# A change to a kernel

A Trainium2 kernel in Tile. Each change is traced through the code before it is run; then its result is given, and at the end why.

## The inputs

From the reference program:

~~~python
kernel_name = 'mk_seq_preln_d1_jaxref_r4_f6ece6'
~~~

The reference program's inputs, by name, type and shape:

~~~text
L0_attn_x: float32 [2, 2048, 256]
L0_attn_W1q: float32 [256, 256]
L0_attn_b1q: float32 [256]
L0_attn_W2q: float32 [256, 256]
L0_attn_b2q: float32 [256]
L0_attn_W1k: float32 [256, 256]
L0_attn_b1k: float32 [256]
L0_attn_W2k: float32 [256, 256]
L0_attn_b2k: float32 [256]
L0_attn_W1v: float32 [256, 256]
L0_attn_b1v: float32 [256]
L0_attn_W2v: float32 [256, 256]
L0_attn_b2v: float32 [256]
L0_attn_ln_w: float32 [256]
L0_attn_ln_b: float32 [256]
L0_ffn_tile_sigs: float32 [8, 32]
L0_ffn_W: float32 [8, 256, 256]
L0_ffn_b: float32 [8, 256]
~~~

## The kernel

This version passes the check below. Parts that the changes do not touch are left out, as marked.

~~~python
from contextlib import ExitStack
import numpy as np
import concourse.bass as bass
import concourse.tile as tile
from concourse import mybir
from concourse.bass import ds
from concourse._compat import with_exitstack
F32 = mybir.dt.float32
FR = mybir.dt.float32r
I32 = mybir.dt.int32
BF = mybir.dt.bfloat16
AF = mybir.ActivationFunctionType
ALU = mybir.AluOpType
AX = mybir.AxisListType
PSUM = bass.MemoryType.PSUM
DRAM = bass.MemoryType.DRAM
P = 128
B_, T, D = 2, 2048, 256
NT = T // P
NE = 8
NPOS = 32
GT = 4
GW = GT * P
# ... lines 24 to 32 stand in the diff
OOB = 1 << 20
PH_TILES = (17, 25, 30, 32)
PH_LAG = (10, 10, 6, 0)
PH_SPAN = (0.9, 0.9, 0.9, 1.0)
NPH = len(PH_TILES)
NBLK = B_ * NT + NE - 1
# ... lines 39 to 45 stand in the diff
    def __init__(self, alloc, tag, bufs):
        self.alloc, self.tag, self.bufs = alloc, tag, bufs
        self.t, self.touch, self.wr, self.rd = None, [], [], []
    def __getitem__(self, i):
        return self.t[i]
    def part(self, k):
        return (self, k)
class Op:
    def __init__(self, **kw):
# ... lines 55 to 63 stand in the diff
                if k is None or kk is None or k == kk:
                    deps[id(p)] = p
            b.rd.append((o, k))
            b.touch.append(o)
        for b, k in [x if isinstance(x, tuple) else (x, None) for x in w]:
            for p, kk in b.wr + b.rd:
                if p is not o and (k is None or kk is None or k == kk):
                    deps[id(p)] = p
            b.wr.append((o, k))
            b.touch.append(o)
            o.w.append(b)
        for p in after:
            deps[id(p)] = p
        o.deps = list(deps.values())
        for p in o.deps:
            p.users.append(o)
        self.ops.append(o)
        return o
    def pe(self, cost, fn, r=(), w=(), **kw):
        o = self.op("PE", cost, fn, r, w, T=self.clock, **kw)
        self.clock += cost
        return o
    def wanted(self):
# ... lines 87 to 97 stand in the diff
                o.ls = min(o.ls, o.est + o.slack)
    def run(self):
        self.wanted()
# ... lines 101 to 113 stand in the diff
            for e in engs:
                cs = []
                for o in avail[e]:
                    t = max(o.rdy, free[e])
                    for b in o.w:
                        if b.t is None:
                            h = hist.setdefault(b.tag, [])
                            if len(h) >= b.bufs:
                                old = h[-b.bufs]
                                for u in old.touch:
                                    if u.end is None:
                                        t = None
                                        break
# ... lines 127 to 132 stand in the diff
                    continue
                t0 = min(c[0] for c in cs)
                o = min((c[1] for c in cs if c[0] <= t0 + 0.01), key=lambda o: o.ls)
# ... lines 136 to 161 stand in the diff
            if o.T is not None:
                drift = t - o.T
            done += 1
            for u in o.users:
# ... lines 166 to 174 stand in the diff
    pool = ctx.enter_context(tc.tile_pool(name="pool", bufs=1))
    ps = ctx.enter_context(tc.tile_pool(name="ps", bufs=5, space=PSUM))
    pso = ctx.enter_context(tc.tile_pool(name="pso", bufs=2, space=PSUM))
    pss = ctx.enter_context(tc.tile_pool(name="pss", bufs=1, space=PSUM))
    dram = ctx.enter_context(tc.tile_pool(name="dram", bufs=1, space=DRAM))
    ncnt = [0]
    def t_(shape, dt, tag, bufs=1, pl=None):
        ncnt[0] += 1
        return (pl or pool).tile(shape, dt, tag=tag, name=f"{tag}_{ncnt[0]}", bufs=bufs)
    def mm_ps():
        return t_([P, 512], F32, "mm", 5, ps)
# ... lines 186 to 190 left out
        lo_eng.tensor_tensor(lo, src, hi, op=ALU.subtract)
# ... lines 192 to 195 left out
    cs = t_([P, C_W], F32, "cs")
    ident = cs[:, C_ID : C_ID + P]
    maskT = cs[:, C_MASK : C_MASK + P]
    bc = t_([P, 10], F32, "bc")
    rows_bc = t_([P, 3, D], F32, "rbc")
    bvc, lnw, lnb = rows_bc[:, 0, :], rows_bc[:, 1, :], rows_bc[:, 2, :]
    plan = Plan()
    SYNC = mybir.DependencyInfo(mybir.DependencyClass.Sync, mybir.DependencyReason.DATA)
    def B(shape, dt, tag, bufs=1, pl=None):
        return Buf(lambda: t_(shape, dt, tag, bufs, pl), tag, bufs)
    def mmB():
        return Buf(mm_ps, "mm", 5)
    def vec(cost, fn, r=(), w=(), **k):
        return plan.op("DVE", cost, fn, r, w, **k)
    def act(cost, fn, r=(), w=(), **k):
        return plan.op("ACT", cost, fn, r, w, **k)
    def gp(cost, fn, r=(), w=(), **k):
        return plan.op("POOL", cost, fn, r, w, **k)
# ... lines 214 to 219 stand in the diff
            nc.tensor.matmul(po, a, b_, start=i == 0, stop=i == len(seq) - 1)
    wst, wh, wl = {}, {}, {}
    def load_w(m, eng="SP", **k):
        wst[m] = B([P, 2, D], F32, "y", 4)
        e = nc.sync if eng == "SP" else nc.scalar
        load(256, lambda: e.dma_start(wst[m].t, wmlp[m].rearrange("(k p) n -> p k n", p=P)), w=[wst[m]], eng=eng, **k)
    def split_w(m):
# ... lines 227 to 233 stand in the diff
        vec(0.075, lambda: nc.vector.bn_aggr(mv.t[:, i, :], st.t), [st], [mv.part(k)], **kw)
    def rstd_of(mv, n, i0=0, k=None, **kw):
        r = B([P, n], F32, f"rstd{n}", 4)
        v = B([P, n], F32, f"veps{n}", 4)
        vec(0.07, lambda: nc.vector.tensor_scalar_add(v.t, mv.t[:, i0 : i0 + n, 1], EPS), [mv.part(k)], [v], **kw)
        gp(
            0.464 if n == 1 else 0.96,
            lambda: nc.gpsimd.tensor_tensor(r.t, v.t, half.to_broadcast([P, n]), op=ALU.pow),
            [v],
            [r],
# ... lines 244 to 253 stand in the diff
            sl = slice(i * GT // parts, (i + 1) * GT // parts)
            load(
                512 / parts,
                lambda sl=sl: nc.sync.dma_start(xt.t[:, sl, :], src[:, sl, :]),
                w=[xt.part(i if parts > 1 else None)],
                **k,
            )
    def ln1(g, own=False, parts=1):
        d = G[g]
        for c in range(GT):
            xp = d["x"].part(c * parts // GT if parts > 1 else None)
# ... lines 265 to 294 stand in the diff
            d["pT"] = [mmB() for _ in range(2)]
        pT = d["pT"]
        def f():
            for c in chunks:
                for k in range(2):
                    nc.tensor.transpose(
                        pT[k].t[:, c * P : (c + 1) * P], d["xn"][c].t[:, k * P : (k + 1) * P], ident
                    )
        pe(0.115 * 2 * len(chunks), f, [d["xn"][c] for c in chunks] + [csa], [b.part(chunks[0]) for b in pT])
        if chunks[-1] == GT - 1:
            d["xh"], d["xl"] = [], []
            for k in range(2):
# ... lines 307 to 318 stand in the diff
        return [b.t for b in bs]
    def u_L1(g, m, o):
        d = G[g]
        pm = mmB()
        osl = slice(o * P, (o + 1) * P)
        def f():
            w_h, w_l = wh[m].t, wl[m].t
            mm6(
                pm.t, [w_h[:, k, osl] for k in range(2)], [w_l[:, k, osl] for k in range(2)], aps(d["xh"]), aps(d["xl"])
            )
        pe(1.31, f, [wh[m], wl[m]] + d["xh"] + d["xl"], [pm])
        h = B([P, GW], FR, "hh", 4)
        l = B([P, GW], FR, "hl", 4)
        h32 = B([P, GW], F32, "f32", F32BUFS)
        act(0.571, lambda: nc.scalar.activation(h.t, pm.t, AF.Gelu, bias=bc[:, 2 * m + o : 2 * m + o + 1]), [pm, bcb], [h])
# ... lines 334 to 340 stand in the diff
        d = G[g]
        pm = mmB()
        osl = slice(o * P, (o + 1) * P)
        hh, hl = d[("hh", m - 3)], d[("hl", m - 3)]
        def f():
            w_h, w_l = wh[m].t, wl[m].t
            mm6(pm.t, [w_h[:, k, osl] for k in range(2)], [w_l[:, k, osl] for k in range(2)], aps(hh), aps(hl))
        pe(1.29, f, [wh[m], wl[m]] + hh + hl, [pm])
# ... lines 349 to 356 left out
    def u_KT(g, cp):
        d = G[g]
        pm = mmB()
        def f():
            for j in range(2):
                c = cp * 2 + j
                for k in range(2):
                    nc.tensor.transpose(
                        pm.t[:, j * D + k * P : j * D + (k + 1) * P], d["k"][k].t[:, c * P : (c + 1) * P], ident
                    )
        pe(0.43, f, d["k"] + [csa], [pm])
        h = B([P, 2 * D], FR if AR else F32, "kt", 4 if not AR else KBUFS)
        act(0.48, lambda: nc.scalar.copy(h.t, pm.t), [pm], [h])
# ... lines 370 to 382 stand in the diff
        pm = mmB()
        def f():
            for c in range(GT):
                csl = slice(c * P, (c + 1) * P)
                for k in range(2):
                    nc.tensor.matmul(
                        pm.t[:, csl], d["k"][k].t[:, csl], d["q"][k].t[:, csl], start=k == 0, stop=k == 1
# ... lines 390 to 402 stand in the diff
        else:
            d["s"] = [s32]
    def u_V(g, cp):
        d = G[g]
        pm = mmB()
        hh, hl = d[("hh", 2)], d[("hl", 2)]
        def f():
            for j in range(2):
                csl = slice((cp * 2 + j) * P, (cp * 2 + j + 1) * P)
                mm6(
                    pm.t[:, j * D : (j + 1) * D],
                    [b.t[:, csl] for b in hh],
                    [b.t[:, csl] for b in hl],
                    [wh[5].t[:, k, :] for k in range(2)],
                    [wl[5].t[:, k, :] for k in range(2)],
                )
# ... lines 419 to 444 left out
        def f():
            if AR:
                (sh, sl), (vh, vl) = d["s"][0], d["v"][c // 2]
                j = c % 2
                seq = [(sh, vh), (sl, vh), (sh, vl)]
                seq = [(a.t[:, c, :], b_.t[:, j, :]) for a, b_ in seq]
            else:
                seq = [(d["s"][0].t[:, c, :], d["v"][c // 2].t[:, c % 2, :])]
            if S:
                seq = [(d["q"][k].t[:, csl], S.t[:, k, :]) for k in range(2)] + seq
            for i, (a, b_) in enumerate(seq):
                nc.tensor.matmul(po.t, a, b_, start=i == 0, stop=i == len(seq) - 1)
# ... lines 457 to 459 left out
        post(dict(po=po, t=t, b=g // GB, g=g, c=c))
    def u_ST(g, c):
# ... lines 462 to 469 left out
        def f():
            for k in range(2):
                ksl = slice(j * D + k * P, j * D + (k + 1) * P)
                if AR:
                    kh, kl = d["kt"][c // 2], d["ktl"][c // 2]
                    vh, vl = d["v"][c // 2]
                    seq = [(kh, vh), (kl, vh), (kh, vl)]
                else:
                    seq = [(d["kt"][c // 2], d["v"][c // 2])]
                for i, (a, b_) in enumerate(seq):
                    nc.tensor.matmul(
                        sp_.t[:, k, :],
                        a.t[:, ksl],
                        b_.t[:, j, :],
                        start=t == 0 and k == 0 and i == 0,
                        stop=True,
                        skip_group_check=True,
                    )
        rd = [d["kt"][c // 2]] + ([d["ktl"][c // 2]] + list(d["v"][c // 2]) if AR else [d["v"][c // 2]])
        pe(0.66 if AR else 0.88, f, rd, [sp_])
        S = state["S"] = B([P, 2, D], F32, "S", 2)
        act(0.48, lambda: nc.scalar.copy(S.t, sp_.t), [sp_], [S])
# ... lines 492 to 498 stand in the diff
                out=bt.t,
                out_offset=None,
                in_=bffn,
                in_offset=bass.IndirectOffsetOnAxis(ap=R["ix"][:, t : t + 1], axis=0),
# ... lines 503 to 505 left out
            w=[bt],
            after=[R["idx_op"]],
            fixed=1.5,
            dma=0.37,
# ... lines 510 to 516 stand in the diff
    def post(p):
        po, g, c = p["po"], p["g"], p["c"]
        gt = p["b"] * NT + p["t"]
        sk = dict(slack=POST)
        mv = B([P, 1, 2], F32, "mvo", 3)
        stats(lambda: po.t, [po], mv, None, 0, **sk)
        r = rstd_of(mv, 1, **sk)
        u = B([P, D], F32, "u", 2)
        vec(
# ... lines 526 to 531 left out
        x1 = B([P, D], F32, "x1", 2)
        xb = G[g]["xb"][c]
        vec(
            0.396,
            lambda: nc.vector.scalar_tensor_tensor(x1.t, u.t, r.t[:, 0:1], xb.t, op0=ALU.mult, op1=ALU.add),
            [u, r, xb],
            [x1],
            **sk,
        )
# ... lines 541 to 547 stand in the diff
            lambda: nc.vector.tensor_copy(
                rw.t[:, 2 * D : RW].bitcast(I32), R["rid"].t[:, gt : gt + 1].to_broadcast([P, RW - 2 * D])
            ),
            [R["rid"]],
# ... lines 552 to 571 stand in the diff
        def f():
# ... lines 573 to 579 stand in the diff
            )
            tc.declare_no_dep(ii.ins, group="srt", reason="every row is written once")
            for q in range(ph):
                tc.declare_no_dep(ii.ins, group=f"ld{q}", reason="the blocks of an earlier part are full")
            tc.add_to_no_dep_group("srt", ii.ins)
            tc.add_to_no_dep_group(f"sc{ph}", ii.ins)
            srt_ins[ph].append(ii.ins.name)
        srt_ops[ph].append(gp(1.04, f, [row], after=[ready], fixed=1.5, dma=0.74, **k))
# ... lines 588 to 601 stand in the diff
        s4 = t_([P, 4, NE], F32, "s4")
        nc.vector.tensor_scalar(s1, sg, 0.0, None, op0=ALU.is_gt)
        nc.vector.tensor_scalar(s2, sg, 0.0, None, op0=ALU.is_lt)
        nc.vector.tensor_tensor(s1, s1, s2, op=ALU.subtract)
        nc.vector.tensor_tensor(
            s4,
            s1.unsqueeze(1).to_broadcast([P, 4, NE]),
            cs[:, C_DG : C_DG + 4].unsqueeze(2).to_broadcast([P, 4, NE]),
            op=ALU.mult,
        )
        R["s4"] = s4
    def u_route():
        for i in range(4):
            nc.tensor.matmul(
                R["pm"][:, i * 4 * NE : (i + 1) * 4 * NE],
                peb.t[:, i * P : (i + 1) * P],
                R["s4"].rearrange("p q e -> p (q e)"),
                start=True,
# ... lines 620 to 634 stand in the diff
            self(nc.vector.tensor_tensor, o, a, b, op=op)
        def red(self, o, i, op):
            self(nc.vector.tensor_reduce, o, i, axis=AX.X, op=op)
    def rt(shape, tag, dt=F32):
        return t_(shape, dt, "r_" + tag)
    def route_idx(pmb):
        sc, eq, oh = (rt([P, NT, NE], t) for t in ("sc", "eq", "oh"))
        first = vec(
# ... lines 643 to 648 left out
            slack=6.0,
# ... lines 650 to 661 left out
        ixi = rt([P, NT], "ixi", I32)
        v.copy(ixi, ix)
        R["oh"], R["ix"], R["sc"], R["eq"] = oh, ixi, sc, eq
        return v.last
    def u_rank():
        W_ = NT * NE
        ohf = R["oh"].rearrange("p t e -> p (t e)")
        nc.tensor.matmul(R["rp"][:, 0:W_], cs[:, C_TRI : C_TRI + P], ohf, start=True, stop=True)
        nc.tensor.matmul(R["rp"][:, W_ : 2 * W_], cs[:, C_ONE : C_ONE + P], ohf, start=True, stop=True)
# ... lines 671 to 686 stand in the diff
        src, dst = rk[:, 1], pa
        st = 1
        while st < NT:
            v.copy(dst[:, :st], src[:, :st])
            v.tt(dst[:, st:], src[:, st:], src[:, : NT - st], ALU.add)
            src, dst = dst, (pb if dst is pa else pa)
# ... lines 693 to 699 stand in the diff
        cn = rt([P, NPH, NE], "cn")
        for k, n in enumerate(PH_TILES):
            if n <= NT:
                v.copy(cn[:, k], pa[:, n - 1])
            else:
# ... lines 705 to 711 stand in the diff
            v.tt(
                ge[:, :, :w],
                cn[:, k].unsqueeze(2).to_broadcast([P, NE, w]),
                lim.unsqueeze(1).to_broadcast([P, NE, w]),
                ALU.is_ge if k < NPH - 1 else ALU.is_gt,
            )
            v.red(cb[:, k], ge[:, :, :w], ALU.add)
        nblk = cb[:, NPH - 1, :]
        ca, cc = rt([P, NPH, NE], "ca"), rt([P, NPH, NE], "cc")
        src, dst = cb, ca
        for st in (1, 2, 4):
            v.copy(dst[:, :, :st], src[:, :, :st])
            v.tt(dst[:, :, st:], src[:, :, st:], src[:, :, : NE - st], ALU.add)
            src, dst = dst, (cc if dst is ca else ca)
# ... lines 726 to 729 left out
        for k in range(NPH):
            t_k = tm[:, k, 1:]
            v.tt(t_k, ic[:, k], q9[:, k, 1:], ALU.subtract)
            v(nc.vector.tensor_scalar_min, t_k, t_k, float(PH_END[k + 1] - PH_END[k]))
            v.tt(q9[:, k + 1, 1:], q9[:, k, 1:], t_k, ALU.add)
        q = rt([P, NPH + 1, NE], "q")
        v.tt(q, q9[:, :, 1:], q9[:, :, :NE], ALU.subtract)
        off = rt([P, NPH, NE], "off")
        v.tt(off, tm[:, :, :NE], q[:, :NPH], ALU.subtract)
        v(nc.vector.tensor_scalar_mul, off, off, float(P))
        for k in range(1, NPH):
            v(nc.vector.tensor_scalar_add, off[:, k], off[:, k], float(P * PH_END[k]))
        thr = rt([P, NPH + 1, NE], "thr")
# ... lines 743 to 749 stand in the diff
            v.tt(lt, lt, cols(doff[:, k], N2), ALU.mult)
            v.tt(sl, sl, lt, ALU.add)
        for b_ in range(B_):
            v.tt(sl[:, b_ * NT : (b_ + 1) * NT], sl[:, b_ * NT : (b_ + 1) * NT], oh, ALU.mult)
        sf, si = rt([P, N2], "sf"), rt([P, N2], "si", I32)
# ... lines 755 to 760 stand in the diff
        v(nc.vector.tensor_scalar_mul, pd, nblk, float(P))
        v.tt(pd, pd, C, ALU.subtract)
        px = rt([P, NE + 1], "px")
        v(nc.vector.memset, px, 0.0)
        src, dst = pd, pn
        pq2 = rt([P, NE], "pq2")
        for st in (1, 2, 4):
            v.copy(dst[:, :st], src[:, :st])
            v.tt(dst[:, st:], src[:, st:], src[:, : NE - st], ALU.add)
            src, dst = dst, (pq2 if dst is pn else pn)
# ... lines 771 to 796 left out
        be, bi = rt([1, NBLK], "be"), rt([1, NBLK], "bi", I32)
        v.red(be, le, ALU.add)
        v(nc.vector.tensor_scalar, be, be, float(NE - 1), float(D), op0=ALU.min, op1=ALU.mult)
        v.copy(bi, be)
        R["be"], R["be_op"] = bi, v.last
    fh = B([P, 2, NE, D], FR, "fh")
    fl = B([P, 2, NE, D], FR, "fl")
    def ffn_weights(e, **k):
# ... lines 805 to 820 stand in the diff
                tc.declare_no_dep(ii.ins, group=f"sc{q}", reason="the blocks of this part are full")
            tc.add_to_no_dep_group(f"ld{ph}", ii.ins)
            for q in range(ph + 1):
                for i in srt_ins[q]:
                    tc.add_manual_dep(ii.ins, i, SYNC, reason="rows of the block")
        load(258 * n, fn, w=[bt], after=[o for q in range(ph + 1) for o in srt_ops[q]])
    def u_FT(f):
        F_load(f)
        n, bt = f["n"], f["bt"]
        pT = mmB()
        def fn():
            for j in range(n):
                for k in range(2):
                    nc.tensor.transpose(
                        pT.t[:, (j * 2 + k) * P : (j * 2 + k + 1) * P], bt.t[:, j, D + k * P : D + (k + 1) * P], ident
                    )
        pe(0.225 * n, fn, [bt, csa], [pT])
# ... lines 838 to 848 stand in the diff
            _, R[("e", ph)] = nc.values_load_multi_w_load_instructions(
                R["be"][0:1, PH_END[ph] : PH_END[ph + 1]],
                engines=(mybir.EngineType.PE,),
                min_val=0,
                max_val=(NE - 1) * D,
                skip_runtime_bounds_check_because="limited to the last expert where it is computed",
            )
        R[("eo", ph)] = pe(0.05, fn, after=[R["be_op"]])
    def u_FM(f):
        n, bt, ph, b0 = f["n"], f["bt"], f["ph"], f["b0"]
        pm = mmB()
        xh, xl = f["xh"], f["xl"]
        def fn():
            for j in range(n):
                e = R[("e", ph)][b0 - PH_END[ph] + j]
                mm6(
                    pm.t[:, j * D : (j + 1) * D],
                    [xh.t[:, (j * 2 + k) * P : (j * 2 + k + 1) * P] for k in range(2)],
                    [xl.t[:, (j * 2 + k) * P : (j * 2 + k + 1) * P] for k in range(2)],
                    [fh.t[:, k, :, :].rearrange("p e o -> p (e o)")[:, ds(e, D)] for k in range(2)],
                    [fl.t[:, k, :, :].rearrange("p e o -> p (e o)")[:, ds(e, D)] for k in range(2)],
                )
# ... lines 871 to 874 left out
        vec(
# ... lines 876 to 881 left out
            slack=FOUT,
# ... lines 883 to 907 left out
    def warm_up(n, after=()):
        def f():
            for _ in range(n):
                nc.tensor.matmul(wps.t[:, :P], wz, wz, start=True, stop=True)
# ... lines 912 to 916 left out
    csa, csb, bcb, rbc, bvb = (fixed_buf(t) for t in (cs, cs, bc, rows_bc, rows_bc))
    def u_signs():
        pm = mmB()
        def f():
            R["pm"] = pm.t
            u_route()
# ... lines 923 to 926 left out
    def u_ranks():
        pm = mmB()
        def f():
            R["rp"] = pm.t
            u_rank()
        pe(0.5, f, [csb], [pm], after=[R["idx_op"]])
        route_slots(pm)
    def begin(it):
# ... lines 935 to 947 left out
        if it == 1:
            for e in range(NE):
                ffn_weights(e, nb=plan.clock + FW_STEP * e)
            for i in range(NE - 1):
                pad_row(i, nb=plan.clock + 8 * i)
    with tc.manual_schedule():
        warm_up(36)
        load_x(0, 2, T=None)
        load(64, lambda: nc.scalar.dma_start(cs[:, 0:P], cst[:, 0:P]), w=[csa], eng="ACT")
        load_w(1, "ACT")
        load_w(0)
# ... lines 959 to 968 stand in the diff
        load(520, lambda: nc.sync.dma_start(rows_bc, brow.unsqueeze(0).to_broadcast([P, 3, D])), w=[rbc, bvb])
        load_x(1)
        load_w(2)
        load(16, lambda: nc.sync.dma_start(R["rid"].t, rowid), w=[R["rid"]])
# ... lines 973 to 977 left out
        vec(0.33, lambda: nc.vector.tensor_scalar_mul(bvc, bvc, SCALE), [rbc], [bvb])
        vec(0.4, route_prep, [sgb, csb], [s4b])
        U, mark = [], {}
        for it in range(-1, NG):
# ... lines 982 to 995 left out
            for i in range(len(M) + 1):
                if i < len(M):
                    U.append(M[i])
                while A and (i in AT_POS or i == len(M)):
                    c = A.pop(0)
                    U.append((u_PV, g, c))
                    mark[g * GT + c] = len(U)
                    U.append((u_ST, g, c))
                    if i < len(M):
                        break
# ... lines 1006 to 1012 stand in the diff
            hi = max(lo, min(len(U), mark[PH_TILES[ph + 1] - 1] + PH_LAG[ph + 1] if ph + 1 < NPH else len(U)))
            hi = lo + PH_SPAN[ph] * (hi - lo)
            ins.append((lo - 12, ph, -1, (F_regs, ph)))
            ins += [(lo + (hi - lo) * i / len(fu), ph, i, u) for i, u in enumerate(fu)]
        ins.sort(key=lambda e: e[:3])
# ... lines 1018 to 1027 left out
_DIV = [
    "0x1.0000000000000p+0", "0x1.1feb340000000p-1", "0x1.43d1360000000p-2", "0x1.6c310e0000000p-3",
    "0x1.9999980000000p-4", "0x1.ccab820000000p-5", "0x1.030dc40000000p-5", "0x1.235a740000000p-6",
    "0x1.47ae140000000p-7", "0x1.7089340000000p-8", "0x1.9e7c660000000p-9", "0x1.d22a500000000p-10",
    "0x1.0624dc0000000p-10", "0x1.26d4280000000p-11", "0x1.4b96c00000000p-12", "0x1.74eea60000000p-13",
]
def _consts():
    c = np.zeros((P, C_W), np.float32)
    c[:, C_ID : C_ID + P] = np.eye(P)
    i = np.arange(P)
# ... lines 1038 to 1043 stand in the diff
    c[:, C_PI : C_PI + NE - 1] = np.arange(NE - 1)[None, :] * P + i[:, None]
    c[:, C_BI : C_BI + 40] = np.arange(40)
    rowid = (np.arange(B_ * NT)[None, :] * P + i[:, None]).astype(np.int32)
    div = np.array([float.fromhex(h) for h in _DIV], np.float32)
    ang = np.arange(T, dtype=np.float32)[:, None] * div
    pe = np.zeros((T, NPOS), np.float32)
    pe[:, 0::2] = np.sin(ang)
    pe[:, 1::2] = np.cos(ang)
    return c, rowid, pe.reshape(4, GW, NPOS).transpose(0, 2, 1).reshape(P, GW)
def kernel(**inputs):
# ... lines 1054 to 1058 left out
    arrays = {
# ... lines 1060 to 1063 left out
        "sigT": np.tile(a["L0_ffn_tile_sigs"].T, (4, 1)),
# ... lines 1065 to 1072 left out
    args = [
        nc.dram_tensor(k, v.shape, mybir.dt.from_np(v.dtype), kind="ExternalInput").ap() for k, v in arrays.items()
    ]
    args.append(nc.dram_tensor("out", (B_ * T, D), F32, kind="ExternalOutput").ap())
# ... lines 1077 to 1080 left out
~~~

## The check

Each version is built for the chip and then run in the instruction-level simulator with its race detector on. The run must end, and the outputs must be finite and agree with the reference within bounds. A version can fail by a data race, a semaphore race, a deadlock, NaN or inf, wrong values, a read of memory that it has not written, or a refusal by the build. The simulator fills memory that was never written with NaN and refuses most reads of bytes that still belong to an earlier tile. Tile gives a tile its slot at its first write; tiles of one tag take their slots in the order in which the code first writes them, while other ready work may be reordered; a deadlock over slots is found when the kernel is built.

## Change 1, to the kernel above

~~~diff
--- before.py
+++ after.py
@@ -24,9 +24,19 @@
 NG = B_ * T // GW
 GB = NG // B_
 FAHEAD = 4
-POST, FOUT = 4.0, 2.5
+POST = 4.0
+FOUT = 2.5
 AT_POS = (1, 4, 7, 11)
-AR, F32BUFS, KBUFS, VBUFS = False, 4, 4, 4
+AR = False
+F32BUFS = 4
+KBUFS = 4
+VBUFS = 4
+RWBUFS = 3
+XBBUFS = 6
+BRBUFS = 4
+XNBUFS = 4
+FLEX = True
+XTRA_PH = 2
 EPS = 1e-5
 SCALE = 1.0 / float(np.sqrt(np.float32(256 * 512)))
 RW = 516
@@ -39,7 +49,7 @@
 PH_END = [0] + [n - NE + 1 for n in PH_TILES[:-1]] + [NBLK]
 FW_STEP = 4.0
 VERBOSE = True
-C_ID, C_MASK, C_TRI, C_ONE, C_IE, C_MT, C_BI, C_PI, C_DG = 0, 128, 256, 384, 512, 520, 552, 592, 599
+C_ID, C_MASK, C_TRI, C_ONE, C_OOB, C_IE, C_MT, C_BI, C_PI, C_DG = 0, 128, 256, 384, 512, 516, 524, 556, 596, 603
 C_W = C_DG + 4
 LAT = 0.18
 class Buf:
@@ -55,9 +65,14 @@
         self.__dict__.update(kw)
 class Plan:
     def __init__(self):
-        self.ops, self.clock = [], 0.0
-    def op(self, eng, cost, fn, r=(), w=(), after=(), slack=None, dma=0.0, fixed=0.0, T=None, nb=0.0):
+        self.ops, self.clock, self.hist = [], 0.0, {}
+    def early(self, b):
+        b.t = b.alloc()
+        self.hist.setdefault(b.tag, []).append(b)
+        return b
+    def op(self, eng, cost, fn, r=(), w=(), after=(), slack=None, dma=0.0, fixed=0.0, T=None, nb=0.0, alt=None):
         o = Op(eng=eng, cost=cost, fn=fn, slack=slack, dma=dma, fixed=fixed, T=T, nb=nb, users=[], w=[], end=None)
+        o.alts = {eng: (cost, fn), **(alt or {})}
         deps = {}
         for b, k in [x if isinstance(x, tuple) else (x, None) for x in r]:
             for p, kk in b.wr:
@@ -87,11 +102,11 @@
         for o in self.ops:
             o.est = max([o.nb] + [d.fin for d in o.deps])
             if o.T is not None:
-                o.est = o.T
+                o.est = max(o.est, o.T)
             o.fin = o.est + o.cost + o.fixed + o.dma + LAT
         for o in reversed(self.ops):
             if o.T is not None:
-                o.ls = o.T
+                o.ls = o.est
                 continue
             o.ls = min([u.ls for u in o.users] + [1e4]) - o.cost - o.fixed - o.dma - LAT
             if o.slack is not None:
@@ -101,13 +116,14 @@
         engs = ("PE", "ACT", "DVE", "POOL", "SP")
         free = {e: 0.0 for e in engs}
         avail = {e: [] for e in engs}
-        hist = {}
+        hist = self.hist
         dma_free = [0.0]
         for o in self.ops:
             o.left = len(o.deps)
             o.rdy = o.nb
             if not o.left:
-                avail[o.eng].append(o)
+                for e in o.alts:
+                    avail[e].append(o)
         drift, done = 0.0, 0
         while done < len(self.ops):
             best = None
@@ -127,6 +143,12 @@
                                     t = max(t, u.end + LAT)
                         if t is None:
                             break
+                    if t is not None and len(o.alts) > 1:
+                        end = t + o.alts[e][0]
+                        if end > o.ls + o.cost + drift and any(
+                            max(o.rdy, free[a]) + o.alts[a][0] < end for a in o.alts if a != e
+                        ):
+                            t = None
                     if t is not None:
                         cs.append((t, o))
                 if not cs:
@@ -136,26 +158,27 @@
                 if e == "PE":
                     soon = [c for c in cs if c[0] <= t0 + PE_WAIT and c[1].ls < o.ls]
                 else:
-                    soon = [c for c in cs if c[0] < t0 + o.cost and c[1].ls < o.ls and c[1].ls + drift < c[0] + URGENT]
+                    soon = [c for c in cs if c[0] < t0 + o.alts[e][0] and c[1].ls < o.ls and c[1].ls + drift < c[0] + URGENT]
                 if soon:
                     t0, o = min(soon, key=lambda c: c[1].ls)
                 if best is None or t0 < best[0]:
-                    best = (t0, o)
+                    best = (t0, o, e)
             if best is None:
                 for e in engs:
                     for o in avail[e]:
                         print("stuck", e, getattr(o.fn, "__name__", o.fn), [b.tag for b in o.w if b.t is None])
                 raise RuntimeError("the plan is stuck")
-            t, o = best
-            e = o.eng
-            avail[e].remove(o)
+            t, o, e = best
+            cost, fn = o.alts[e]
+            for a in o.alts:
+                avail[a].remove(o)
             for b in o.w:
                 if b.t is None:
                     b.t = b.alloc()
                     hist.setdefault(b.tag, []).append(b)
-            o.fn()
-            o.start, o.end = t, t + o.cost + o.fixed
-            free[e] = t + o.cost
+            fn()
+            o.start, o.end = t, t + cost + o.fixed
+            free[e] = t + cost
             if o.dma:
                 dma_free[0] = max(o.end - DMA_END, dma_free[0]) + o.dma
                 o.end = dma_free[0] + DMA_END
@@ -166,9 +189,12 @@
                 u.left -= 1
                 u.rdy = max(u.rdy, o.end + LAT)
                 if not u.left:
-                    avail[u.eng].append(u)
+                    for a in u.alts:
+                        avail[a].append(u)
         return max(o.end for o in self.ops)
-PE_WAIT, URGENT, DMA_END = 0.3, 0.6, 0.8
+PE_WAIT = 0.3
+URGENT = 0.6
+DMA_END = 0.8
 @with_exitstack
 def tile_kernel(ctx: ExitStack, tc: tile.TileContext, x, wmlp, bcol, brow, sigT, peT, wffn, bffn, cst, rowid, out):
     nc = tc.nc
@@ -214,6 +240,12 @@
     def load(kb, fn, r=(), w=(), eng="SP", **k):
         return plan.op(eng, 0.47 if eng == "SP" else 0.06, fn, r, w, fixed=1.55 if eng == "SP" else 1.95, dma=kb / 352.0, **k)
     pe = plan.pe
+    def tt(n, outf, af, bf, op, r, w, prefer="DVE", psum=False, **k):
+        def on(e):
+            return lambda: e.tensor_tensor(outf(), af(), bf(), op=op)
+        c = {"DVE": (0.065 + n / 960, on(nc.vector)), "POOL": (0.15 + n / 475, on(nc.gpsimd))}
+        a = {e: v for e, v in c.items() if e != prefer}
+        return plan.op(prefer, *c[prefer], r, w, alt=None if psum else a, **k)
     def mm6(po, lh, ll, rh, rl):
         seq = [(a, b_) for a, b_ in zip(lh, rh)] + [(a, b_) for a, b_ in zip(ll, rh)] + [(a, b_) for a, b_ in zip(lh, rl)]
         for i, (a, b_) in enumerate(seq):
@@ -227,7 +259,9 @@
         wh[m] = B([P, 2, D], FR, f"wh{m}")
         wl[m] = B([P, 2, D], FR, f"wl{m}")
         act(0.52, lambda: nc.scalar.copy(wh[m].t, wst[m].t), [wst[m]], [wh[m]])
-        gp(1.23, lambda: nc.gpsimd.tensor_tensor(wl[m].t, wst[m].t, wh[m].t, op=ALU.subtract), [wst[m], wh[m]], [wl[m]])
+        tt(
+            512, lambda: wl[m].t, lambda: wst[m].t, lambda: wh[m].t, ALU.subtract, [wst[m], wh[m]], [wl[m]], "POOL"
+        )
     def stats(src, reads, mv, k, i, **kw):
         st = B([P, 6], F32, "bst", 4)
         vec(0.335, lambda: nc.vector.bn_stats(st.t, src()), reads, [st], **kw)
@@ -244,10 +278,30 @@
             **kw,
         )
         return r
-    G = [dict(r=[None] * GT, xn=[None] * GT, xb=[None] * GT) for _ in range(NG)]
+    def negmean(mv, r, n, k, i0=0, **kw):
+        nb = B([P, n], F32, f"nb{n}", 4)
+        def on(e):
+            return lambda: e.scalar_tensor_tensor(
+                nb.t, mv.t[:, i0 : i0 + n, 0], -1.0, r.t, op0=ALU.mult, op1=ALU.mult
+            )
+        plan.op("DVE", 0.07, on(nc.vector), [mv.part(k), r], [nb], **kw)
+        return nb
+    def normalize(outf, srcf, meanf, rf, nbf, r, w, **k):
+        plan.op(
+            "DVE",
+            0.323,
+            lambda: nc.vector.tensor_scalar(outf(), srcf(), meanf(), rf(), op0=ALU.subtract, op1=ALU.mult),
+            r,
+            w,
+            alt={"ACT": (0.32, lambda: nc.scalar.activation(outf(), srcf(), AF.Identity, bias=nbf(), scale=rf()))},
+            **k,
+        )
+    G = [dict(r=[None] * GT, nb=[None] * GT, xn=[None] * GT, xb=[None] * GT) for _ in range(NG)]
     def load_x(g, parts=1, **k):
         d = G[g]
-        xt = d["x"] = B([P, GT, D], F32, "x", 2)
+        xt = d["x"] = Buf(
+            lambda: t_([P, 2 * RW], F32, "x", 2)[:, : GT * D].rearrange("p (c d) -> p c d", c=GT), "x", 2
+        )
         d["mv"] = B([P, GT, 2], F32, "mv1", 2)
         src = x[g * GW : (g + 1) * GW, :].rearrange("(c p) d -> p c d", p=P)
         for i in range(parts):
@@ -265,30 +319,30 @@
             stats(lambda c=c: d["x"].t[:, c, :], [xp], d["mv"], c, c)
             if own:
                 d["r"][c] = (rstd_of(d["mv"], 1, c, c), 0)
+                d["nb"][c] = (negmean(d["mv"], d["r"][c][0], 1, c, c), 0)
         if not own:
             r4 = rstd_of(d["mv"], GT)
             d["r"] = [(r4, c) for c in range(GT)]
+            nb4 = negmean(d["mv"], r4, GT, None)
+            d["nb"] = [(nb4, c) for c in range(GT)]
         for c in range(GT):
             xp = d["x"].part(c * parts // GT if parts > 1 else None)
-            xn = d["xn"][c] = B([P, D], F32, "xn", 4)
+            xn = d["xn"][c] = B([P, D], F32, "xn", XNBUFS)
             rb, i = d["r"][c]
-            vec(
-                0.323,
-                lambda c=c, xn=xn, rb=rb, i=i: nc.vector.tensor_scalar(
-                    xn.t,
-                    d["x"].t[:, c, :],
-                    d["mv"].t[:, c, 0:1],
-                    rb.t[:, i : i + 1],
-                    op0=ALU.subtract,
-                    op1=ALU.mult,
-                ),
-                [xp, d["mv"].part(c), rb],
+            nb, ni = d["nb"][c]
+            normalize(
+                lambda xn=xn: xn.t,
+                lambda c=c: d["x"].t[:, c, :],
+                lambda c=c: d["mv"].t[:, c, 0:1],
+                lambda rb=rb, i=i: rb.t[:, i : i + 1],
+                lambda nb=nb, ni=ni: nb.t[:, ni : ni + 1],
+                [xp, d["mv"].part(c), rb, nb],
                 [xn],
             )
     def xb_of(g, c):
         d = G[g]
-        xb = d["xb"][c] = B([P, D], F32, "xb", 6)
-        gp(0.69, lambda: nc.gpsimd.tensor_tensor(xb.t, d["x"].t[:, c, :], lnb, op=ALU.add), [d["x"], rbc], [xb])
+        xb = d["xb"][c] = B([P, D], F32, "xb", XBBUFS)
+        tt(256, lambda: xb.t, lambda: d["x"].t[:, c, :], lambda: lnb, ALU.add, [d["x"], rbc], [xb], "POOL")
     def u_X(g, chunks=range(GT)):
         d = G[g]
         if "pT" not in d:
@@ -307,12 +361,7 @@
                 h = B([P, GW], FR, "xh", 2)
                 l = B([P, GW], FR, "xl", 2)
                 act(0.48, lambda h=h, k=k: nc.scalar.copy(h.t, pT[k].t), [pT[k]], [h])
-                vec(
-                    0.602,
-                    lambda l=l, h=h, k=k: nc.vector.tensor_tensor(l.t, pT[k].t, h.t, op=ALU.subtract),
-                    [pT[k], h],
-                    [l],
-                )
+                tt(512, lambda l=l: l.t, lambda k=k: pT[k].t, lambda h=h: h.t, ALU.subtract, [pT[k], h], [l], psum=True)
                 d["xh"].append(h)
                 d["xl"].append(l)
     def aps(bs):
@@ -334,7 +383,7 @@
         act(
             0.571, lambda: nc.scalar.activation(h32.t, pm.t, AF.Gelu, bias=bc[:, 2 * m + o : 2 * m + o + 1]), [pm, bcb], [h32]
         )
-        vec(0.602, lambda: nc.vector.tensor_tensor(l.t, h32.t, h.t, op=ALU.subtract), [h32, h], [l])
+        tt(512, lambda: l.t, lambda: h32.t, lambda: h.t, ALU.subtract, [h32, h], [l])
         d.setdefault(("hh", m), []).append(h)
         d.setdefault(("hl", m), []).append(l)
     def u_L2(g, m, o):
@@ -370,13 +419,13 @@
         d.setdefault("kt", []).append(h)
         if AR:
             l = B([P, 2 * D], FR, "ktl", KBUFS)
-            vec(0.602, lambda: nc.vector.tensor_tensor(l.t, pm.t, h.t, op=ALU.subtract), [pm, h], [l])
+            tt(512, lambda: l.t, lambda: pm.t, lambda: h.t, ALU.subtract, [pm, h], [l], psum=True)
             d.setdefault("ktl", []).append(l)
     def hilo(src, shape, tag, bufs, d, key):
         h = B(shape, FR, tag + "h", bufs)
         l = B(shape, FR, tag + "l", bufs)
         act(0.52, lambda: nc.scalar.copy(h.t, src.t), [src], [h])
-        gp(1.23, lambda: nc.gpsimd.tensor_tensor(l.t, src.t, h.t, op=ALU.subtract), [src, h], [l])
+        tt(512, lambda: l.t, lambda: src.t, lambda: h.t, ALU.subtract, [src, h], [l], "POOL")
         d.setdefault(key, []).append((h, l))
     def u_SC(g):
         d = G[g]
@@ -390,13 +439,15 @@
                     )
         pe(1.78, f, d["k"] + d["q"], [pm])
         s32 = B([P, GT, P], F32, "s32", 1 if AR else 2)
-        vec(
-            0.602,
-            lambda: nc.vector.tensor_tensor(
-                s32.t, pm.t.rearrange("p (c i) -> p c i", c=GT), maskT.unsqueeze(1).to_broadcast([P, GT, P]), op=ALU.mult
-            ),
+        tt(
+            512,
+            lambda: s32.t,
+            lambda: pm.t.rearrange("p (c i) -> p c i", c=GT),
+            lambda: maskT.unsqueeze(1).to_broadcast([P, GT, P]),
+            ALU.mult,
             [pm, csb],
             [s32],
+            psum=True,
         )
         if AR:
             hilo(s32, [P, GT, P], "s", 2, d, "s")
@@ -492,7 +543,7 @@
     brs = {}
     bst_ops = []
     def bias_gather(t):
-        bt = B([P, D], F32, "br", 4)
+        bt = B([P, D], F32, "br", BRBUFS)
         gp(
             1.04,
             lambda: nc.gpsimd.indirect_dma_start(
@@ -510,7 +561,7 @@
         )
         bst_ops.append(load(128, lambda: nc.sync.dma_start(bstage[t * P : (t + 1) * P, :], bt.t), [bt]))
     def bias_row(gt):
-        br = B([P, D], F32, "br", 4)
+        br = B([P, D], F32, "br", BRBUFS)
         t = gt % NT
         load(128, lambda: nc.sync.dma_start(br.t, bstage[t * P : (t + 1) * P, :]), w=[br], after=bst_ops)
         return br
@@ -541,7 +592,7 @@
         mv2 = B([P, 1, 2], F32, "mvp", 3)
         stats(lambda: x1.t, [x1], mv2, None, 0, **sk)
         r2 = rstd_of(mv2, 1, **sk)
-        rw = B([P, RW], F32, "rw", 3)
+        rw = B([P, RW], F32, "rw", RWBUFS)
         br = bias_row(gt)
         vec(
             0.071,
@@ -552,20 +603,22 @@
             [rw.part(2)],
             **sk,
         )
-        gp(0.69, lambda: nc.gpsimd.tensor_tensor(rw.t[:, 0:D], x1.t, br.t, op=ALU.add), [x1, br], [rw.part(0)], **sk)
-        vec(
-            0.323,
-            lambda: nc.vector.tensor_scalar(
-                rw.t[:, D : 2 * D], x1.t, mv2.t[:, 0, 0:1], r2.t[:, 0:1], op0=ALU.subtract, op1=ALU.mult
-            ),
-            [x1, mv2, r2],
+        tt(256, lambda: rw.t[:, 0:D], lambda: x1.t, lambda: br.t, ALU.add, [x1, br], [rw.part(0)], "POOL", **sk)
+        nb2 = negmean(mv2, r2, 1, None, **sk)
+        normalize(
+            lambda: rw.t[:, D : 2 * D],
+            lambda: x1.t,
+            lambda: mv2.t[:, 0, 0:1],
+            lambda: r2.t[:, 0:1],
+            lambda: nb2.t[:, 0:1],
+            [x1, mv2, r2, nb2],
             [rw.part(1)],
             **sk,
         )
         ph = min(k for k in range(NPH) if gt < PH_TILES[k])
         scatter_row(ph, rw, lambda: R["slot"][:, gt : gt + 1], R["slot_op"], **sk)
     def pad_row(i, **k):
-        scatter_row(NPH - 1, ztb, lambda: R["pad"][:, i : i + 1], R["pad_op"], **k)
+        scatter_row(NPH - 1, csb, lambda: R["pad"][:, i : i + 1], R["pad_op"], **k)
     srt_ops = [[] for _ in range(NPH)]
     srt_ins = [[] for _ in range(NPH)]
     def scatter_row(ph, row, sl, ready, **k):
@@ -573,7 +626,7 @@
             ii = nc.gpsimd.indirect_dma_start(
                 out=srt,
                 out_offset=bass.IndirectOffsetOnAxis(ap=sl(), axis=0),
-                in_=row.t,
+                in_=row.t[:, 0:RW],
                 in_offset=None,
                 bounds_check=NBLK * P - 1,
                 oob_is_err=False,
@@ -588,14 +641,10 @@
     R = dict(rid=B([P, B_ * NT], I32, "rid"))
     srt = dram.tile([NBLK * P, RW], F32, tag="srt", name="srt")
     bstage = dram.tile([T, D], F32, tag="bstage", name="bstage")
-    zt = t_([P, RW], F32, "zt")
     sg = t_([P, NE], F32, "sg")
     peb = B([P, GW], F32, "q32", 4)
     sgb, s4b = Buf(None, "sgb", 1), Buf(None, "s4b", 1)
-    ztb = Buf(None, "ztb", 1)
-    ztb.t, sgb.t, s4b.t = zt, sg, 0
-    def route_loads():
-        pass
+    sgb.t, s4b.t = sg, 0
     def route_prep():
         s1 = t_([P, NE], F32, "s1")
         s2 = t_([P, NE], F32, "s2")
@@ -620,15 +669,15 @@
                 stop=True,
             )
     class Chain:
-        def __init__(self, last, slack):
-            self.last, self.slack = last, slack
+        def __init__(self, last, slack, tmp=None):
+            self.last, self.slack, self.w = last, slack, [tmp] if tmp else []
         def __call__(self, f, *a, **k):
             size = int(np.prod(a[0].shape[1:]))
             if f is not nc.vector.tensor_reduce:
                 cost = 0.065 + size / 960
             else:
                 cost = 0.065 + int(np.prod(a[1].shape[1:])) / 960
-            self.last = vec(cost, lambda: f(*a, **k), after=[self.last], slack=self.slack)
+            self.last = vec(cost, lambda: f(*a, **k), w=self.w, after=[self.last], slack=self.slack)
         def copy(self, o, i):
             self(nc.vector.tensor_copy, o, i)
         def tt(self, o, a, b, op):
@@ -671,16 +720,20 @@
     def route_slots(pmb):
         N2 = B_ * NT
         oh = R["oh"]
-        rk = rt([P, 2, NT, NE], "rk")
+        tmp = plan.early(B([P, 2, RW], F32, "fb", FAHEAD))
+        S_ = NT * NE
+        big = tmp.t.rearrange("p j c -> p (j c)")
+        rk = big[:, : 2 * S_].rearrange("p (a t e) -> p a t e", a=2, e=NE)
         first = vec(
             0.35,
             lambda: nc.vector.tensor_copy(
                 rk, R["rp"][:, : 2 * NT * NE].rearrange("p (a t e) -> p a t e", a=2, e=NE)
             ),
             [pmb],
+            [tmp],
             slack=4.0,
         )
-        v = Chain(first, 10.0)
+        v = Chain(first, 10.0, tmp)
         def cols(a, n):
             return a.unsqueeze(1).to_broadcast([P, n, NE])
         pa, pb = R["sc"], R["eq"]
@@ -693,7 +746,7 @@
             st *= 2
         pa = src
         cnt = pa[:, NT - 1, :]
-        rks = rt([P, N2, NE], "rks")
+        rks = big[:, 2 * S_ : 4 * S_].rearrange("p (t e) -> p t e", e=NE)
         v.tt(rks[:, :NT], rk[:, 0], rk[:, 1], ALU.subtract)
         v.tt(rks[:, :NT], rks[:, :NT], pa, ALU.add)
         v.tt(rks[:, NT:], rks[:, :NT], cols(cnt, NT), ALU.add)
@@ -705,7 +758,8 @@
                 v.tt(cn[:, k], cnt, pa[:, n - NT - 1], ALU.add)
         C = cn[:, NPH - 1, :]
         cb = rt([P, NPH, NE], "cb")
-        ge = rt([P, NE, N2], "ge")
+        lt = big[:, 4 * S_ : 6 * S_].rearrange("p (n e) -> p n e", e=NE)
+        ge = big[:, 4 * S_ : 6 * S_].rearrange("p (e n) -> p e n", e=NE)
         for k in range(NPH):
             lim = cs[:, C_MT + 1 : C_MT + N2] if k < NPH - 1 else cs[:, C_MT : C_MT + N2]
             w = lim.shape[1]
@@ -743,7 +797,7 @@
         v(nc.vector.tensor_scalar_mul, thr, q, float(P))
         doff = rt([P, NPH, NE], "doff")
         v.tt(doff[:, : NPH - 1], off[:, : NPH - 1], off[:, 1:], ALU.subtract)
-        sl, lt = rt([P, N2, NE], "sl"), ge.rearrange("p e n -> p (e n)").rearrange("p (n e) -> p n e", e=NE)
+        sl = big[:, 6 * S_ : 8 * S_].rearrange("p (n e) -> p n e", e=NE)
         v.tt(sl, rks, cols(off[:, NPH - 1], N2), ALU.add)
         for k in range(NPH - 1):
             v.tt(lt, rks, cols(thr[:, k + 1], N2), ALU.is_lt)
@@ -755,6 +809,7 @@
         v.red(sf, sl, ALU.add)
         v.copy(si, sf)
         R["slot"], R["slot_op"] = si, v.last
+        v.w = []
         v.slack = 40.0
         npad = NE - 1
         pd, pn = rt([P, NE], "pd"), rt([P, NE], "pn")
@@ -805,16 +860,22 @@
         st = B([P, 2, D], F32, "y", 4)
         load(256, lambda: nc.sync.dma_start(st.t, wffn[e].rearrange("(k p) n -> p k n", p=P)), w=[st], **k)
         act(0.52, lambda: nc.scalar.copy(fh.t[:, :, e, :], st.t), [st], [fh.part(e)])
-        vec(
-            0.602,
-            lambda: nc.vector.tensor_tensor(fl.t[:, :, e, :], st.t, fh.t[:, :, e, :], op=ALU.subtract),
+        tt(
+            512,
+            lambda: fl.t[:, :, e, :],
+            lambda: st.t,
+            lambda: fh.t[:, :, e, :],
+            ALU.subtract,
             [st, fh.part(e)],
             [fl.part(e)],
             slack=12.0,
         )
     def F_load(f):
         ph, b0, n = f["ph"], f["b0"], f["n"]
-        bt = f["bt"] = B([P, 2, RW], F32, "fb", FAHEAD)
+        if ph >= XTRA_PH and f["i"] % (FAHEAD + 2) >= FAHEAD:
+            bt = f["bt"] = B([P, 2, RW], F32, "x", 2)
+        else:
+            bt = f["bt"] = B([P, 2, RW], F32, "fb", FAHEAD)
         def fn():
             ii = nc.sync.dma_start(bt.t[:, :n, :], srt[b0 * P : (b0 + n) * P, :].rearrange("(j p) c -> p j c", p=P))
             for q in range(ph + 1, NPH):
@@ -838,11 +899,15 @@
         xh = f["xh"] = B([P, 512], FR, "fxh", 2)
         xl = f["xl"] = B([P, 512], FR, "fxl", 2)
         act(0.46, lambda: nc.scalar.copy(xh.t[:, : n * D], pT.t[:, : n * D]), [pT], [xh])
-        vec(
-            0.602,
-            lambda: nc.vector.tensor_tensor(xl.t[:, : n * D], pT.t[:, : n * D], xh.t[:, : n * D], op=ALU.subtract),
+        tt(
+            256 * n,
+            lambda: xl.t[:, : n * D],
+            lambda: pT.t[:, : n * D],
+            lambda: xh.t[:, : n * D],
+            ALU.subtract,
             [pT, xh],
             [xl],
+            psum=True,
         )
     def F_regs(ph):
         def fn():
@@ -959,10 +1024,6 @@
         load(5, lambda: nc.scalar.dma_start(bc, bcol), w=[bcb], eng="ACT")
         load(4, lambda: nc.scalar.dma_start(sg, sigT), w=[sgb], eng="ACT")
         load(256, lambda: nc.scalar.dma_start(peb.t, peT), w=[peb], eng="ACT")
-        def zeros():
-            nc.gpsimd.memset(zt[:, : 2 * D], 0.0)
-            nc.gpsimd.memset(zt[:, 2 * D : RW].bitcast(I32), OOB)
-        zo = gp(0.5, zeros, w=[ztb], nb=3.0)
         load(240, lambda: nc.sync.dma_start(cs[:, P:], cst[:, P:]), w=[csb])
         load_w(4)
         act(0.1, lambda: nc.scalar.activation(warm, half, AF.Gelu), slack=0.0)
@@ -1006,7 +1067,7 @@
         ins = []
         for ph in range(NPH):
             fs = [
-                dict(ph=ph, b0=b0, n=min(2, PH_END[ph + 1] - b0)) for b0 in range(PH_END[ph], PH_END[ph + 1], 2)
+                dict(ph=ph, b0=b0, i=b0 // 2, n=min(2, PH_END[ph + 1] - b0)) for b0 in range(PH_END[ph], PH_END[ph + 1], 2)
             ]
             fu = expert_units(fs)
             lo = mark[PH_TILES[ph] - 1] + PH_LAG[ph]
@@ -1038,6 +1099,7 @@
     c[:, C_MASK : C_MASK + P] = i[:, None] <= i[None, :]
     c[:, C_TRI : C_TRI + P] = i[:, None] < i[None, :]
     c[:, C_ONE : C_ONE + P] = 1.0
+    c.view(np.int32)[:, C_OOB : C_OOB + RW - 2 * D] = OOB
     c[:, C_IE : C_IE + NE] = np.arange(NE) - NE
     c[:, C_MT : C_MT + 32] = np.arange(32) * P
     c[:, C_DG : C_DG + 4] = i[:, None] // NPOS == np.arange(4)
~~~

### Trace

1. Hunks in order.
 - Constants split into single names; `RWBUFS=3`, `XBBUFS=6`, `BRBUFS=4`, `XNBUFS=4` keep their old values; `XTRA_PH=2`; `C_OOB=512` inserted, later columns shift by 4.
 - `Plan`: `hist` moves to the object, `early` allocates ahead, `alts` lets an op go to either of two engines.
 - `tt`, `negmean`, `normalize` added; tags `nb1` and `nb4`, 4 slots each.
 - `x` tiles become `[P, 2*RW]`; splits and adds go through `tt`.
 - Scatter source becomes `row.t[:, 0:RW]`; pad rows read `cs`; `zt` and its memsets go.
 - `route_slots` places `rk`, `rks`, `ge`/`lt` and `sl` in one early `fb` tile.
 - `F_load` may use tag `x`; `i=b0//2`.

2. Constant columns. `C_IE` 516 plus 8 is 524; `C_MT` 524 plus 32 is 556; `C_BI` 556 plus 40 is 596; `C_PI` 596 plus 7 is 603; `C_DG` 603 plus 4 gives `C_W` 607. `C_OOB` takes 512 to 515, and `RW - 2 * D` is 4. No ranges overlap. `cs` and the host array both use `C_W`.

3. Pad row. Who writes `cs[:, 0:516]` before the scatter? `cs[:, 0:P]` comes from the ACT load and `cs[:, P:]` from the SP load. The plan names only `csb`, but the pads also come `after` `R["pad_op"]`, deep in routing, whose signs and rank steps rest on `cs`. Tile itself tracks the actual read of both ranges. The 512 data values are identity, mask, triangle and ones: 0 or 1, finite. Columns 512 to 515 hold the int32 bits of 1<<20, the same bits the memset used to write. They move as fp32 bytes in a copy without a cast. The token index is therefore still out of bounds and pad outputs are dropped; nonzero pad data cannot reach a real token, since each row of an expert matmul stands alone.

4. Scatter declarations. The groups `srt`, `sc` and `ld` excuse scatter against scatter and later-part scatter against load. Could they hide a hazard on `cs`? The writers of `cs` are the two loads, in no group. `rw` and the `fb`/`x` slots are different tags, so the excused pairs share only DRAM `srt`, as their reason states.

5. The early tile. `tmp` has 2*516 = 1032 floats and `S_` = 16*8 = 128. `rk` covers 0 to 255, `rks` 256 to 511, `lt`/`ge` 512 to 767, `sl` 768 to 1023; the end, 1024, fits. `ge` as `[8, 32]` and `lt` as `[32, 8]` share bytes as before: the `ge` loop ends in `cb` before `lt` is written. The scan reads `rk[:, 1]` into `pa`, then swaps between `pa` and `pb`, never writing `rk`. First writes: the copy fills all 256 of `rk`; `rks[:, :NT]` and then `rks[:, NT:]` fill `rks`; `sl` is filled by `v.tt(sl, rks, ...)`.

6. Lifetime of `tmp`. Is the `fb` slot reused too soon? `alloc` runs at plan construction and `hist["fb"]` gets `tmp` first; in `run` its `b.t` is not None, so it is not appended again. Every chain op up to `R["slot_op"]` carries `w=[tmp]`, hence is in `tmp.touch`; `v.w = []` follows `v.copy(si, sf)`, after the last printed use of the scratch. `[tmp] if tmp` is true because `Buf` has no `__len__`. The other `fb` tiles are first written by `F_load`, whose `after` holds scatters that wait for `slot_op`, so `tmp` is written first in its tag. The fifth `fb` tile waits until all touches of `tmp` have ended. The lines between the pad prefix and `be` are left out.

7. Tag `x`. The slot is 4128 bytes; the x view takes 1024 floats, reshaped to `(c d)`, so slices `[:, c, :]` are unchanged. `PH_END` is 0, 10, 18, 23, 39. For part 2, b0 = 18, 20, 22 gives i = 9, 10, 11; i%6 = 3, 4, 5, so i = 10 and 11 go to `x`. For part 3, b0 = 23, 25, ... 37 gives i = 11 to 18; 11, 16 and 17 use `x`. A one-block load (b0 = 22) writes `:1`, and `u_FT` transposes only `j < n`, so no unwritten half is read there. Could an `F_load` in `x` block a later x load that it itself awaits? It is ready only after the scatters of its own rows, so every x tile it rests on is already loaded. Its release needs `u_FT` and its later readers, not a new x tile. The run order picks slots only when the tile two back has all touches ended, so order of first writes matches order of release.

8. Engines of `tt`. Operands in PSUM: `pT[k].t` with `psum=True`, `pm.t` in KT and SC with `psum=True`, the expert `pT` with `psum=True`. Each drops the POOL alternative, as the Trainium skill's PSUM page demands of GpSimd. The movable ones (`h32`, `wst`, `x`, `x1` with `br`, `st` with `fh`) are SBUF only. DVE and POOL both write float32r subtractions in the earlier code. Arguments fit: `plan.op(prefer, cost, fn, r, w, alt=...)`, and `alt=None` becomes `{}`.

9. `normalize` on ACT. The ScalarE page gives func(scale*in + bias), with both as `[128,1]` pointers. `nb` is mean * -1 * r, so x*r - mean*r equals (x-mean)*r up to fp32 rounding. Indices: own case `negmean(..., 1, c, c)` reads `mv[:, c, 0]` with `r.t` `[P,1]`, and `nb` index 0; the group case is `[P,4]` with index c. `nb` is listed as a read, so its producer precedes. The page says cheap functions such as identity are in every table set, so Gelu is not disturbed.

10. Can the chooser strand an op? `t = None` when the op is late and another engine's estimate, which ignores slot waits, ends sooner. With a long slot wait both engines can reject the same op at once. It then stays in `avail` on both while other ops raise `free[DVE]`, `free[POOL]` or `free[ACT]`. "the plan is stuck" needs no other candidate on any engine. Most DVE, ACT, PE and SP ops have a single engine, and the tail of the kernel is expert work whose splits read PSUM and have no alternative; so starvation seems unlikely, but the printed lines do not exclude it. This is the loose end.

11. Removals. `zt`, `ztb`, `zo` and `route_loads` have no printed use left. Space falls by 2064 bytes for `zt` and four 1 KiB scratch tiles, against 64 bytes for `x` and tiny `nb` tiles.

12. Weighing. Numerics, slots, engines and first writes all close. The riskiest new access is the routing scratch in the `fb` slot, closed by `w=self.w` up to `R["slot_op"]` together with the scatter dependency of `F_load`. What remains is the planner's double rejection and a few unprinted lines. The forecast is a pass.

Verdict before the run: it passes the check (chance of passing: 83 in 100).

### Result

The version passed the check.

## Why change 1 passed

A near version was refused by the build:

~~~text
ValueError: I-587 (InstTensorTensor): ins[0], tensor 'mm_168_547', is in PSUM, which the Pool engine (nc.gpsimd) cannot read or write, and the compiler refuses it. Issue this instruction on nc.vector or nc.scalar, or give it a tensor in SBUF
  line 1138, in kernel: tile_kernel(tc, *args)
  line 1084, in tile_kernel: t_end = plan.run()
  line 179, in run: fn()
  line 245, in <lambda>: return lambda: e.tensor_tensor(outf(), af(), bf(), op=op)
~~~

From that version to this one:

~~~diff
--- before.py
+++ after.py
@@ -241,10 +241,10 @@
         return plan.op(eng, 0.47 if eng == "SP" else 0.06, fn, r, w, fixed=1.55 if eng == "SP" else 1.95, dma=kb / 352.0, **k)
     pe = plan.pe
-    def tt(n, outf, af, bf, op, r, w, prefer="DVE", **k):
+    def tt(n, outf, af, bf, op, r, w, prefer="DVE", psum=False, **k):
         def on(e):
             return lambda: e.tensor_tensor(outf(), af(), bf(), op=op)
         c = {"DVE": (0.065 + n / 960, on(nc.vector)), "POOL": (0.15 + n / 475, on(nc.gpsimd))}
         a = {e: v for e, v in c.items() if e != prefer}
-        return plan.op(prefer, *c[prefer], r, w, alt=a if FLEX else None, **k)
+        return plan.op(prefer, *c[prefer], r, w, alt=None if psum else a, **k)
     def mm6(po, lh, ll, rh, rl):
         seq = [(a, b_) for a, b_ in zip(lh, rh)] + [(a, b_) for a, b_ in zip(ll, rh)] + [(a, b_) for a, b_ in zip(lh, rl)]
@@ -362,5 +362,5 @@
                 l = B([P, GW], FR, "xl", 2)
                 act(0.48, lambda h=h, k=k: nc.scalar.copy(h.t, pT[k].t), [pT[k]], [h])
-                tt(512, lambda l=l: l.t, lambda k=k: pT[k].t, lambda h=h: h.t, ALU.subtract, [pT[k], h], [l])
+                tt(512, lambda l=l: l.t, lambda k=k: pT[k].t, lambda h=h: h.t, ALU.subtract, [pT[k], h], [l], psum=True)
                 d["xh"].append(h)
                 d["xl"].append(l)
@@ -420,5 +420,5 @@
         if AR:
             l = B([P, 2 * D], FR, "ktl", KBUFS)
-            tt(512, lambda: l.t, lambda: pm.t, lambda: h.t, ALU.subtract, [pm, h], [l])
+            tt(512, lambda: l.t, lambda: pm.t, lambda: h.t, ALU.subtract, [pm, h], [l], psum=True)
             d.setdefault("ktl", []).append(l)
     def hilo(src, shape, tag, bufs, d, key):
@@ -448,4 +448,5 @@
             [pm, csb],
             [s32],
+            psum=True,
         )
         if AR:
@@ -907,4 +908,5 @@
             [pT, xh],
             [xl],
+            psum=True,
         )
     def F_regs(ph):
~~~

`tt` now lets the planner choose between DVE and POOL for a subtraction or addition. The easiest place to break is an operand still in PSUM. The call in `u_X` reads `pT[k].t`, the one in `u_SC` reads `pm.t`, and the expert split reads `pT.t[:, : n * D]`. All three buffers come from `mmB`, pool `ps`, space PSUM.

In the near version every `tt` had `alt=a if FLEX else None`, and `FLEX = True`, so `on(nc.gpsimd)` was an allowed choice for these calls. `plan.run()` took it, and the build refused `I-587 (InstTensorTensor)`, whose `ins[0]` is `mm_168_547`, in PSUM. The message does not say which of the three calls issued it.

The passing version has `alt=None if psum else a` and `psum=True` on each, so `o.alts` holds DVE only. The `ktl` call has it too, but `AR = False` leaves it unbuilt. The remaining movable calls read SBUF tiles: `wst`, `h32`, `x`, `x1`, `br`, `st`.

The deciding rule, that GpSimd cannot read or write PSUM, is in the message and on the Trainium skill's PSUM page.

The other risk, the routing scratch in an `fb` slot, is held by `w=self.w` up to `R["slot_op"]`, which the scatters before each `F_load` await. No run printed here tests its removal.

On a chip. No chip run of this version is shown, and a pass in the simulator leaves that open.

The trace in hindsight. The forecast was right. Step 8 decided it: it lists the PSUM operands, finds `psum=True` on each, and names the refused alternative that the near version met. Steps 5 to 7 recount correctly: the scratch ends at 1024 of 1032 floats, and the `fb` loads that use tag `x` are i = 10 and 11 in part 2, and 11, 16 and 17 in part 3. The pass settles the doubt of step 10: the planner did not get stuck with these costs. The reason given there, that starvation "seems unlikely", was a guess. Step 3's claim that pad outputs are dropped rested on left-out lines of the output scatter. Step 6 noted that the lines between the pad prefix and `be` are left out.

To carry over. When a change lets a scheduler choose between VectorE and GpSimd, list every call that gains the choice and check where each operand lives. Any call with a PSUM operand must not have GpSimd as an option.
